# A change to a kernel

A Trainium2 kernel in raw Bass. Each change is traced through the code before it is run; then its result is given, and at the end why.

## The inputs

From the reference program:

~~~python
kernel_name = 'mk_decoder_preln_d1_seqx_r4_1d4873'
~~~

The reference program's inputs, by name, type and shape:

~~~text
x: float32 [8, 256, 256]
ctx_1024: float32 [8, 256, 256]
L0_attn_W_K: float32 [256, 256]
L0_attn_W_V: float32 [256, 256]
L0_attn_W1: float32 [64, 256]
L0_attn_W2: float32 [256, 64]
L0_attn_m1: float32 [64, 256]
L0_attn_m2: float32 [256, 64]
L0_xattn_Wq: float32 [256, 256]
L0_xattn_bq: float32 [256]
L0_xattn_Wk: float32 [256, 256]
L0_xattn_bk: float32 [256]
L0_xattn_Wv: float32 [256, 256]
L0_xattn_bv: float32 [256]
L0_ffn_Wqkv: float32 [6, 256, 3072]
L0_ffn_q_scale: float32 [6, 64]
L0_ffn_k_scale: float32 [6, 64]
L0_ffn_Wo: float32 [6, 1024, 256]
L0_ffn_ln_g: float32 [6, 256]
L0_ffn_ln_b: float32 [6, 256]
L0_ffn_W1: float32 [6, 256, 1364]
L0_ffn_b1: float32 [6, 1364]
L0_ffn_W2: float32 [6, 682, 256]
L0_ffn_b2: float32 [6, 256]
~~~

## The kernel

This version passes the check below. Parts that the changes do not touch are left out, as marked.

~~~python
import concourse.bass as bass
from concourse import mybir
from contextlib import ExitStack
FP32 = mybir.dt.float32
FP32R = mybir.dt.float32r
ALU = mybir.AluOpType
ACT = mybir.ActivationFunctionType
AXIS_X = mybir.AxisListType.X
P = 128
BATCH, TOKENS, DIM = 8, 256, 256
TILES = TOKENS // P
HALVES = DIM // P
MEMORY = 64
DEPTH, HEADS, HEAD_DIM, WINDOW = 6, 16, 64, 64
INNER = HEADS * HEAD_DIM
FFN = int(DIM * 4 * 2 / 3)
FFN_TILES = (FFN + P - 1) // P
FFN_REST = FFN - (FFN_TILES - 1) * P
# ... lines 19 to 23 left out
PAIRS = HEADS // 2
GROUPS = 2
GROUP_HEADS = HEADS // GROUPS
GROUP = GROUP_HEADS * HEAD_DIM
QUAD_HEADS = 4
FULL = FFN - FFN_REST
GATE_REST = 64
REST_AGAIN = GATE_REST - FFN_REST
REST_ROWS = GATE_REST + FFN_REST + FFN_REST - REST_AGAIN
REST_PLACES = ((0, 0, FFN_REST), (1, FFN_REST, GATE_REST), (0, GATE_REST, GATE_REST + FFN_REST), (1, GATE_REST + FFN_REST, REST_ROWS))
# ... lines 34 to 40 stand in the diff
WEIGHT_LOADS = (32, 64, 80, 112, 112, 128)
LAYER_COLS = (HALVES * 3 * GROUP, HALVES * 3 * GROUP, PAIRS * DIM, HALVES * FFN, HALVES * FFN, FFN_TILES * DIM)
COLS_UPTO = [sum(LAYER_COLS[:blk]) for blk in range(len(LAYER_COLS) + 1)]
SLOT_CHUNKS, CHUNK_PIECES = 2, 2
LAYER_CHUNKS = SLOT_CHUNKS * (BATCH - 2)
# ... lines 46 to 101 stand in the diff
def is_filled(n, item):
    kind = item[0]
    if kind in ("unit", "turn"):
# ... lines 105 to 111 stand in the diff
    at, slots = RING_FILLS.index((item, half)), 0
    j = at
    while slots > -3:
        j -= 1
        if j < 0:
            j, slots = j + len(RING_FILLS), slots - 1
        if RING_BANK[j] == RING_BANK[at] and (not isinstance(n, int) or is_filled(n + slots, RING_FILLS[j][0])):
            return n + slots, RING_FILLS[j]
    return None
def wait(eng, semaphore, value):
    if not isinstance(value, int) or value > 0:
        eng.wait_ge(semaphore, value)
def wait_apart(eng, semaphore, value, passed):
    eng.wait_ge(semaphore, value)
    eng.sem_inc(passed, 1)
class Slot:
    def __init__(self, n, layer=0, attend=True, ffn=True, late=True, early=True,
                 late_layer=None, early_layer=None, switch=None, next_batch=None, ffn_batch=None, chunk=None):
        self.n, self.layer, self.attend, self.ffn, self.late, self.early = n, layer, attend, ffn, late, early
# ... lines 131 to 134 left out
        self.last = isinstance(layer, int) and layer == DEPTH - 1
        self.next_batch, self.ffn_batch = next_batch, ffn_batch
    def first_head(self, k):
        return HEADS * self.n + QUAD_HEADS * k
    def does(self, item):
        kind = item[0]
# ... lines 141 to 147 stand in the diff
            return self.late if item[1] else self.early
        if kind == "input":
            return self.early
        return self.ffn
def run_slots(eng, slot):
    slot(Slot(-1, attend=False, ffn=False, late=False, next_batch=0))
# ... lines 154 to 163 left out
    last = DEPTH - 1
    slot(Slot(STEPS - 1, last, early=False, ffn_batch=BATCH - 2))
    slot(Slot(STEPS, last, attend=False, late=False, early=False, ffn_batch=BATCH - 1))
class Weights:
    STAGING = (SLOT_CHUNKS + 1) * CHUNK
    def __init__(self, nc, ctx, D):
        def two(name, shape):
            return [ctx.enter_context(nc.sbuf_tensor(f"{name}{part}", shape, FP32R)) for part in range(2)]
# ... lines 172 to 175 left out
        self.down = two("w_down", [P, FFN_TILES - 1, DIM])
        self.rest = ctx.enter_context(nc.sbuf_tensor("w_rest", [P, DIM], FP32R))
        self.rest_moved = ctx.enter_context(nc.semaphore("w_rest_moved"))
        self.staging = ctx.enter_context(nc.sbuf_tensor("staging", [P, self.STAGING], FP32))
        self.loaded, self.high, self.low = (ctx.enter_context(nc.semaphore(name)) for name in ("w_loaded", "w_high", "w_low"))
        self.raw_loaded, self.chunk_high, self.chunk_low = (ctx.enter_context(nc.semaphore(name))
                                                            for name in ("raw_loaded", "chunk_high", "chunk_low"))
        self.chunk_stored = ctx.enter_context(nc.semaphore("chunk_stored"))
        self.fetched = [ctx.enter_context(nc.semaphore(f"w_fetched{blk}")) for blk in range(len(LAYER_COLS))]
    def staged(self, blk):
# ... lines 186 to 191 left out
        at = 0 if blk == 3 else HALVES * 3 * GROUP - HALVES * FFN
        return self.staging[:, at:at + HALVES * FFN].rearrange("p (k n) -> p k n", k=HALVES)
    def split_views(self, blk):
# ... lines 195 to 199 left out
        if blk < 5:
            pieces = []
            at, rest = (FULL, 2 * FULL + GATE_REST) if blk == 3 else (0, 2 * FULL)
# ... lines 203 to 208 left out
        last, rest = FFN_TILES - 2, s[0:REST_ROWS, FFN_TILES - 1]
        return pieces + [[(s[:, last], self.down[0][:, last], self.down[1][:, last]),
                          (rest, self.rest[0:REST_ROWS], rest.bitcast(FP32R))]]
    def move_rest(self, sp):
        sp.wait_ge(self.low, LAYER_PIECES)
        low = self.staged(len(LAYER_COLS) - 1)[:, FFN_TILES - 1]
# ... lines 215 to 217 left out
    def stage(self, sp, blk):
# ... lines 219 to 227 left out
        elif blk < 5:
            cols = slice(FFN, 2 * FFN) if blk == 3 else slice(0, FFN)
# ... lines 230 to 232 left out
    def split_high(self, act, blk, piece):
# ... lines 234 to 237 left out
    def split_low(self, eng, blk, piece):
        eng.wait_ge(self.high, PIECES_UPTO[blk] + piece + 1)
        for raw, high, low in self.split_views(blk)[piece]:
# ... lines 241 to 266 left out
    def fetch(self, sp, blk, layer):
        sp.wait_ge(self.chunk_stored, layer * (LAYER_CHUNKS * 32) + LAYER_CHUNKS * 32 + 1)
        for part in range(2):
            cols = self.D["w_parts"][layer, part].rearrange("p c n -> p (c n)")[:, COLS_UPTO[blk]:COLS_UPTO[blk + 1]]
# ... lines 271 to 290 left out
        self.D, self.half = D, half
        self.x = [gates[:, TILES * j:TILES * j + TILES, :] for j in range(self.COUNT - 1)] + [res[:]]
        self.st = []
        at = HALVES * 3 * GROUP
# ... lines 295 to 337 left out
def front(nc, T, D, W, N):
    with ExitStack() as ctx:
        def sb(name, shape, dt=FP32):
            return ctx.enter_context(nc.sbuf_tensor(name, shape, dt))
        def sem(name):
            return ctx.enter_context(nc.semaphore(name))
# ... lines 344 to 358 left out
        qT = [sb(f"fqT{j}", [P, HALVES, TOKENS]) for j in range(QUAD)]
# ... lines 360 to 362 left out
        pr = xnT
# ... lines 364 to 372 left out
        bank = [[ctx.enter_context(nc.psum_tensor(f"fb{j}{i}", [P, 2, DIM], FP32)) for i in range(2)]
                for j in range(QUAD - 1)]
# ... lines 375 to 382 left out
        turned, turned_out = sem("f_turned"), sem("f_turned_out")
# ... lines 384 to 387 left out
        score_ready, top, shift = sem("f_score_ready"), sem("f_top"), sem("f_shift")
        probs, inverse = sem("f_probs"), sem("f_inverse")
        probs_turned, probs_out = sem("f_probs_turned"), sem("f_probs_out")
# ... lines 391 to 584 left out
                    pool.tensor_tensor(rstd[j][:], mv[j][:, :, 1], T["half"][:, 0:TILES], ALU.pow).then_inc(root, 1)
# ... lines 586 to 591 left out
        def _(dve):
# ... lines 593 to 629 left out
            for i in range(QUADS):
# ... lines 631 to 650 left out
                for j in range(QUAD):
                    dve.wait_ge(probs, i * QUAD + j + 1)
                    dve.reciprocal(rs[j][:], sm[j][:]).then_inc(inverse, 1)
                def add_cross(j):
                    k = i * QUAD + j
                    dve.wait_ge(cross_ready, k + 1)
                    dve.wait_ge(inverse, k + 1)
# ... lines 658 to 674 left out
def layers(nc, T, D, W, N):
    with ExitStack() as ctx:
        def sb(name, shape, dt=FP32):
            return ctx.enter_context(nc.sbuf_tensor(name, shape, dt))
        def sem(name):
            return ctx.enter_context(nc.semaphore(name))
        w_qkv, w_out, w_up, w_down = W.qkv, W.out, W.up, W.down
        params = sb("params", [P, 2 * FFN_TILES + 2 * HALVES])
        b_down = sb("b_down", [P, DIM])
        qk_scales = sb("qk_scales", [P, 2, 2, HEAD_DIM // 2])
        tables = sb("tables", [P, 4, TILES, HEAD_DIM])
        y_in = T["y_in"]
        xT = [sb(f"xT{s}", [P, HALVES, TOKENS + 2], FP32R) for s in range(2)]
        sums_sq = sb("sums_sq", [P, 4, GROUP_HEADS])
        query_scale = sb("query_scale", [P, TILES, HEADS])
        with_cos = sb("with_cos", [P, 4, GROUP])
        with_sin = sb("with_sin", [P, 4, GROUP])
        qT = sb("qT", [P, PAIRS, TOKENS])
# ... lines 693 to 702 stand in the diff
        ln_mv = sb("ln_mv", [P, TILES, 2])
        ln_rstd = sb("ln_rstd", [P, TILES])
        xn = sb("xn", [P, TILES, DIM])
        xnT = [sb(f"nT{s}", [P, HALVES, TOKENS], FP32R) for s in range(2)]
# ... lines 707 to 714 stand in the diff
        cleared, mid_loaded = sem("cleared"), [sem(f"mid_loaded{g}") for g in range(GROUPS)]
        y_loaded, res_loaded, y_stored = T["y_loaded"], sem("res_loaded"), sem("y_stored")
        input_filled, input_read, input_split = sem("input_filled"), sem("input_read"), sem("input_split")
        unit_filled, unit_read = ([sem(f"{name}{g}") for g in range(GROUPS)] for name in ("unit_filled", "unit_read"))
        turn_filled, turn_read = ([sem(f"{name}{g}") for g in range(GROUPS)] for name in ("turn_filled", "turn_read"))
        squares_summed, floored, parts_ready = sem("squares_summed"), sem("floored"), sem("parts_ready")
# ... lines 721 to 727 stand in the diff
        ln_stated, ln_moments, ln_root, ln_done = sem("ln_stated"), sem("ln_moments"), sem("ln_root"), sem("ln_done")
        ln_floor = sem("ln_floor")
        xn_turned, xn_read, gate_filled, gate_read = sem("xn_turned"), sem("xn_read"), sem("gate_filled"), sem("gate_read")
        value_filled, value_read, rest_read = sem("value_filled"), sem("value_read"), sem("rest_read")
        rest_high, rest_low, rest_moved = sem("rest_high"), sem("rest_low"), sem("rest_moved")
# ... lines 733 to 736 left out
        block = ctx.enter_context(nc.Block())
        ident, mask, half, gates, res = T["ident"], T["mask"], T["half"], T["gates"], T["res"]
        def as_tiles(seq):
            return seq.rearrange("(t p) d -> p t d", p=P)
        def bank(item, half=0):
            return ring[bank_of(item, half)]
        def wide_bank(item):
            return bank(item)[:].rearrange("p (k n) -> p k n", k=2)
# ... lines 745 to 748 left out
        def values_made(m, g):
            return m * 6 + VALUES_DONE[g]
# ... lines 751 to 757 left out
        def _(sp):
            def load_tables(layer):
                wait(sp, parts_ready, layer * (BATCH * ROTATIONS))
                sp.dma_start(tables[:], D["rope"]).then_inc(tables_loaded, 16)
            def load_scales(layer):
                wait(sp, tables_built, layer)
                sp.dma_start(qk_scales[:], D["qk_scales"][layer].rearrange("(a b c) -> a b c", a=2, b=2).unsqueeze(0)
                             .broadcast_to([P, 2, 2, HEAD_DIM // 2])).then_inc(scales_loaded, 16)
            def load_mid(m, g):
                sp.wait_ge(unit_read[g], values_made(m, g))
                cols = slice(g * GROUP, (g + 1) * GROUP)
# ... lines 769 to 777 left out
            def slot(s):
# ... lines 779 to 823 left out
                if s.ffn:
                    sp.wait_ge(rest_high, f + 1)
                    at = 0
# ... lines 827 to 840 left out
                if s.ffn:
                    wait(sp, acc_read, f * 2 + 2 + 1)
# ... lines 843 to 853 left out
        def _(pe):
            PASSES = ((0, 0), (1, 0), (0, 1))
            def bank_free(s, item, half=0):
                before = fill_before(s.n, item, half)
                if before is None:
                    return
                n, (item, half) = before
                kind, f = item[0], n - 1
                if kind == "unit":
                    g, u = item[1:]
                    m = n if g else n + 1
                    if u < 4:
                        pe.wait_ge(parts_ready, rotation(m, g, u))
                    else:
                        pe.wait_ge(unit_read[g], unit_fill(m, g, u))
                elif kind == "turn":
                    g, u = item[1:]
                    pe.wait_ge(turn_read[g], turn_fill(n if g else n + 1, g, u))
                elif kind == "input":
                    pe.wait_ge(input_read, (n + 1) * HALVES + half + 1)
                    pe.wait_ge(input_split, (n + 1) * HALVES + half + 1)
# ... lines 875 to 880 stand in the diff
                    pe.wait_ge(rest_read, f + 1)
                elif kind == "gate":
                    pe.wait_ge(gate_read, f * 3 + item[1] + 1)
                else:
                    pe.wait_ge(value_read, f * 3 + item[1] + 1)
            def dense(s, item):
                n, kind = s.n, item[0]
                f = n - 1
                if kind == "input":
                    m = n + 1
                    pe.wait_ge(y_loaded, m * 16 + 16)
                    for h in range(HALVES):
                        bank_free(s, item, h)
                        for t in range(TILES):
                            last = pe.transpose(bank(item, h)[:, t * P:(t + 1) * P], y_in[:, t, h * P:(h + 1) * P], ident[:])
                        last.then_inc(input_filled, 1)
                elif kind == "unit":
# ... lines 898 to 913 left out
                elif kind == "turn":
# ... lines 915 to 921 left out
                    for p in range(4):
                        cols = slice(p * P, (p + 1) * P)
# ... lines 924 to 944 left out
                elif kind in ("gate", "value"):
# ... lines 946 to 952 left out
                    for k in range(1 if kind == "value" and i == 2 else 2):
                        col = (2 * i + k) * P + (FULL if kind == "gate" else 0)
                        for h in range(HALVES):
                            for a, w in PASSES:
                                last = pe.matmul(wide_bank(item)[:, k, :], w_up[w][:, h, col:col + P], xnT[a][:, h, :],
                                                 start=(h == 0 and (a, w) == PASSES[0]), stop=(h == HALVES - 1 and (a, w) == PASSES[-1]))
                    last.then_inc(gate_filled if kind == "gate" else value_filled, 1)
                elif kind == "down":
# ... lines 961 to 970 left out
                    if i == 2:
                        pe.wait_ge(rest_low, f + 1)
                        pe.wait_ge(rest_moved, f * 32 + 32)
                        for t in range(TILES):
                            last = pe.matmul(acc[:, t, :], rest_parts[0:REST_ROWS, t * P:(t + 1) * P], W.rest[0:REST_ROWS, :],
# ... lines 976 to 1012 stand in the diff
                    pe.matmul(o[:, P:P + WINDOW], v_mid[:, cols], pT[:, P:P + WINDOW], start=True, stop=True)
                for o, cols, pT in heads:
                    pe.matmul(o[:, P + WINDOW:TOKENS], v[:, 1, cols], pT[:, P + WINDOW:TOKENS], start=True, stop=True).then_inc(mixed, 1)
            def slot(s):
                if isinstance(s.n, int) and s.n == -1:
                    pe.wait_ge(W.low, LAYER_PIECES)
                for item in PE_ORDER:
                    if not s.does(item):
# ... lines 1021 to 1031 stand in the diff
                        dense(s, item)
            pe.sem_inc(h_used, 1)
            run_slots(pe, slot)
        @block.scalar
        def _(act):
            def dense(s, item):
                n, kind = s.n, item[0]
                f = n - 1
                if kind == "input":
                    m = n + 1
                    for h in range(HALVES):
                        act.wait_ge(input_filled, m * HALVES + h + 1)
                        act.copy(xT[0][:, h, h:h + TOKENS], bank(item, h)[:, 0:TOKENS]).then_inc(input_read, 1)
                elif kind == "unit":
# ... lines 1046 to 1048 left out
                    if u < 4:
# ... lines 1050 to 1053 left out
                        act.activation(with_sin[:, u, :], bank(item)[:], ACT.Square, scale=1.0 if u % 2 else 1.0 / QK_SCALE).then_inc(unit_read[g], 1)
                    else:
                        wait(act, mixed, m * HEADS - HEADS + GROUP_HEADS * (g + 1) if not (isinstance(m, int) and m == 0) else 0)
                        act.copy(v[:, u - 4, g * GROUP:(g + 1) * GROUP], bank(item)[:]).then_inc(unit_read[g], 1)
                elif kind == "turn":
# ... lines 1059 to 1061 left out
                    wait(act, scores_ready, m * HEADS - HEADS + GROUP_HEADS * (g + 1) if not (isinstance(m, int) and m == 0) else 0)
                    dst = (kT if u % 2 else qT)[:, 4 * g:4 * g + 4, (u // 2) * P:(u // 2 + 1) * P]
                    act.copy(dst, bank(item)[:].rearrange("p (a b) -> p a b", a=4)).then_inc(turn_read[g], 1)
                elif kind == "norm_turn":
                    act.wait_ge(xn_turned, f + 1)
                    act.wait_ge(params_loaded, s.layer * 32 + 32)
                    at = 2 * FFN_TILES
                    for h in range(HALVES):
                        last = act.activation(xn[:, h, :], wide_bank(item)[:, h, :], ACT.Identity, bias=params[:, at + HALVES + h:at + HALVES + h + 1],
                                              scale=params[:, at + h:at + h + 1])
                    last.then_inc(xn_read, 1)
                    act.wait_ge(xn_read, f + 1)
                    act.copy(xnT[0][:], xn[:]).then_inc(xn_high, 1)
                elif kind == "gate":
                    i = item[1]
                    act.wait_ge(gate_filled, f * 3 + i + 1)
                    if i == 0 and isinstance(n, int) and n == 1:
                        act.wait_ge(N.y_stored, N.COUNT * 16)
                    if i == 0:
                        wait(act, h_low, f * 3 + 1)
                    for k in range(2):
                        j = 2 * i + k
                        rows = slice(0, P) if j < FFN_TILES - 1 else slice(GATE_REST, GATE_REST + FFN_REST)
                        last = act.activation(gates[rows, j, :], wide_bank(item)[rows, k, :], ACT.Gelu,
                                              bias=params[rows, FFN_TILES + j:FFN_TILES + j + 1])
                    last.then_inc(gate_read, 1)
                elif kind == "value":
                    i = item[1]
                    act.wait_ge(value_read, f * 3 + i + 1)
                    wait(act, h_used, f * 3 + i + 1)
                    tiles = min(2, FFN_TILES - 1 - 2 * i)
                    act.copy(hT[0][:, 0:tiles, :], gates[:, 2 * i:2 * i + tiles, :]).then_inc(h_high, 1)
                elif kind == "rest_high":
# ... lines 1095 to 1128 stand in the diff
                for item in ACT_ORDER:
# ... lines 1130 to 1136 stand in the diff
                            copy_turned(s, item)
# ... lines 1138 to 1144 stand in the diff
        @block.gpsimd
        def _(pool):
            pool.memset(xn[0:1, 0, P:DIM], 0.0).then_inc(row_cleared, 1)
            for part in range(2):
                pool.memset(xT[part][:, 1, 0:1].bitcast(FP32), 0.0).then_inc(cleared, 1)
            def dense(s, item):
                n, kind = s.n, item[0]
                f = n - 1
                if kind == "rotate":
# ... lines 1154 to 1160 left out
                    if u % 2 == 0:
                        wait(pool, scores_masked, m * HEADS - HEADS + GROUP_HEADS * (g + 1) if not (isinstance(m, int) and m == 0) else 0)
                    if u % 2 == 0:
                        pool.tensor_tensor(query_scale[:, u // 2, g * GROUP_HEADS:(g + 1) * GROUP_HEADS], sums_sq[:, u, :],
                                           half[:, 0:GROUP_HEADS], ALU.pow).then_inc(rotated, 1)
# ... lines 1166 to 1173 left out
                elif kind == "norm_stats":
# ... lines 1175 to 1177 left out
                    pool.tensor_tensor(ln_rstd[:], ln_mv[:, :, 1], half[:, 0:TILES], ALU.pow).then_inc(ln_root, 1)
# ... lines 1179 to 1203 left out
        def _(dve):
            def build_tables(layer):
                dve.wait_ge(scales_loaded, layer * 16 + 16)
                dve.wait_ge(tables_loaded, layer * 16 + 16)
                for part in range(2):
                    scale = qk_scales[:, part].unsqueeze(1).broadcast_to([P, TILES, 2, HEAD_DIM // 2])
# ... lines 1210 to 1214 left out
            def dense(s, item):
# ... lines 1216 to 1223 left out
                elif kind == "rotate":
# ... lines 1225 to 1228 left out
                    made = bank(("unit", g, u))
                    dve.wait_ge(unit_read[g], unit_fill(m, g, u))
                    def heads(ap):
# ... lines 1232 to 1273 left out
                    dve.scalar_tensor_tensor(gates[0:FFN_REST, j, :], wide_bank(("gate", 2))[0:FFN_REST, 1, :], params[0:FFN_REST, j:j + 1],
                                             gates[GATE_REST:GATE_REST + FFN_REST, j, :], ALU.add, ALU.mult).then_inc(rest_read, 1)
# ... lines 1276 to 1284 left out
                elif kind == "low":
# ... lines 1286 to 1290 left out
                elif kind == "rest_low":
                    dve.wait_ge(rest_high, f + 1)
                    dve.tensor_tensor(rest_parts[GATE_REST:GATE_REST + FFN_REST, :], gates[0:FFN_REST, FFN_TILES - 1, :],
                                      rest_parts[0:FFN_REST, :].bitcast(FP32), ALU.subtract).then_inc(rest_low, 1)
                elif kind == "residual":
# ... lines 1296 to 1298 left out
            def mask_scores(s, k, j):
                H = s.first_head(k)
                if j == 0:
# ... lines 1302 to 1332 stand in the diff
                    N.take_stats(dve, N.COUNT - 1)
                    N.aggregate(dve, N.COUNT - 1)
                    for j in range(N.COUNT):
                        N.apply(dve, j)
                for item in DVE_ORDER:
                    if isinstance(s.n, int) and s.n == -1 and item == ("rotate", 0, 0):
                        build_tables(0)
                    if s.switch == "projections" and item == ("rotate", 0, 0):
                        build_tables(s.layer + 1)
                    if s.does(item):
                        kind = item[0]
                        if kind == "mask":
                            mask_scores(s, item[1], item[2])
# ... lines 1346 to 1356 stand in the diff
                        N.add_last(dve, acc)
            for semaphore in (acc_read, xn_low, h_low):
                dve.sem_inc(semaphore, 1)
            run_slots(dve, slot)
def decoder_kernel(nc, D):
    with ExitStack() as ctx:
        T = {
            "ident": ctx.enter_context(nc.sbuf_tensor("ident", [P, P], FP32)),
            "mask": ctx.enter_context(nc.sbuf_tensor("mask", [P, BAND], FP32)),
            "half": ctx.enter_context(nc.sbuf_tensor("half", [P, GROUP_HEADS], FP32)),
            "y_in": ctx.enter_context(nc.sbuf_tensor("y_in", [P, TILES, DIM], FP32)),
            "y_loaded": ctx.enter_context(nc.semaphore("y_loaded")),
        }
        T["acc"] = ctx.enter_context(nc.psum_tensor("acc", [P, TILES, DIM], FP32))
        T["gates"] = ctx.enter_context(nc.sbuf_tensor("gates", [P, FFN_TILES, TOKENS], FP32))
        T["res"] = ctx.enter_context(nc.sbuf_tensor("res", [P, TILES, DIM], FP32))
        W = Weights(nc, ctx, D)
        N = LastNorm(nc, ctx, D, T["gates"], T["res"], W, T["half"])
        front(nc, T, D, W, N)
        layers(nc, T, D, W, N)
def shape_constants():
# ... lines 1378 to 1383 left out
    mask = np.concatenate([band[0:P, 0:P], late], axis=1)
# ... lines 1385 to 1390 left out
    scale = (base[None, :] ** power[:, None]).astype(f32)
# ... lines 1392 to 1397 left out
def kernel(**inputs):
# ... lines 1399 to 1407 left out
    def down_rows(down):
        rest = down[:, FULL:]
        none = np.zeros((len(down), P - REST_ROWS, DIM), down.dtype)
        return np.concatenate([down, rest[:, :REST_AGAIN], rest, rest[:, REST_AGAIN:], none], axis=1)
    def next_weights(qkv, out, up, down):
# ... lines 1413 to 1416 left out
        down = down_rows(down).reshape(layers, FFN_TILES, P, DIM).transpose(0, 2, 1, 3).reshape(layers, P, LAYER_COLS[5])
# ... lines 1418 to 1439 left out
                                  columns(a["L0_ffn_ln_b"])], axis=2),
        "qk_scales": np.concatenate([a["L0_ffn_q_scale"], a["L0_ffn_k_scale"]], axis=1),
# ... lines 1442 to 1448 stand in the diff
    D["w_parts"] = nc.dram_tensor("w_parts_scratch", (DEPTH - 1, 2, P, LAYER_CHUNKS, CHUNK), FP32, kind="Internal").ap()
    for name in ("x2", "y"):
        D[name] = nc.dram_tensor(f"{name}_scratch", (BATCH, TOKENS, DIM), FP32, kind="Internal").ap()
# ... lines 1452 to 1454 left out
~~~

## The check

Each version is built for the chip and then run in the instruction-level simulator with its race detector on. The run must end, and the outputs must be finite and agree with the reference within bounds. A version can fail by a data race, a semaphore race, a deadlock, NaN or inf, wrong values, a read of memory that it has not written, or a refusal by the build. The simulator fills memory that was never written with NaN and refuses most reads of bytes that still belong to an earlier tile.

## Change 1, to the kernel above

~~~diff
--- before.py
+++ after.py
@@ -34,7 +34,7 @@
 W1_COLS = 2 * FULL + P
 BAND = TILES * P
 ROTATIONS = 8
-RING = 4
+RING = 7
 WEIGHT_PIECES = (6, 6, 4, 3, 3, 3)
 LAYER_PIECES = sum(WEIGHT_PIECES)
 PIECES_UPTO = [sum(WEIGHT_PIECES[:blk]) for blk in range(len(WEIGHT_PIECES) + 1)]
@@ -46,56 +46,50 @@
 CHUNK = COLS_UPTO[-1] // LAYER_CHUNKS
 PIECE = CHUNK // CHUNK_PIECES
 PE_ORDER = [
-    ("scores", 0), ("mix", 3), ("unit", 1, 0), ("unit", 1, 1), ("project_out", 0), ("unit", 1, 2), ("unit", 1, 3),
-    ("project_out", 1), ("turn", 1, 0), ("turned", 0, 0), ("turned", 0, 1),
-    ("scores", 1), ("mix", 0), ("turn", 1, 1), ("unit", 1, 4), ("unit", 1, 5), ("turn", 1, 3), ("turned", 1, 0), ("turn", 1, 2),
-    ("input",), ("turned", 1, 1), ("norm_turn",),
-    ("scores", 2), ("mix", 1), ("unit", 0, 0), ("gate", 0), ("gate", 1), ("unit", 0, 1), ("gate", 2), ("value", 0),
-    ("unit", 0, 2), ("turned", 2, 0), ("unit", 0, 3), ("turned", 2, 1),
-    ("scores", 3), ("mix", 2), ("value", 1), ("down", 0), ("unit", 0, 4), ("unit", 0, 5), ("value", 2), ("down", 1),
-    ("turn", 0, 2), ("turn", 0, 1), ("turned", 3, 0), ("turn", 0, 0), ("turn", 0, 3), ("down", 2), ("turned", 3, 1),
+    ("scores", 0),
+    ("scores", 1), ("mix", 2), ("mix", 3), ("unit", 1, 0), ("unit", 1, 1), ("unit", 1, 2), ("unit", 1, 3), ("project_out", 0),
+    ("project_out", 1), ("turned", 0, 0), ("turned", 0, 1), ("turn", 1, 0), ("turned", 1, 0), ("turn", 1, 1), ("turned", 1, 1),
+    ("unit", 1, 4), ("unit", 1, 5), ("turn", 1, 2), ("turn", 1, 3), ("input",),
+    ("scores", 2),
+    ("scores", 3), ("mix", 0), ("mix", 1), ("norm_turn",), ("unit", 0, 0), ("gate", 0), ("gate", 1), ("unit", 0, 1),
+    ("gate", 2), ("value", 0), ("unit", 0, 2), ("turned", 2, 0), ("unit", 0, 3), ("turned", 2, 1), ("value", 1), ("down", 0),
+    ("turned", 3, 0), ("unit", 0, 4), ("turned", 3, 1), ("value", 2), ("down", 1), ("unit", 0, 5), ("turn", 0, 2),
+    ("turn", 0, 1), ("turn", 0, 0), ("turn", 0, 3), ("down", 2),
 ]
 ACT_ORDER = [
-    ("out", 3), ("unit", 1, 0), ("exp", 0, 0), ("unit", 1, 1), ("exp", 0, 1), ("unit", 1, 2), ("unit", 1, 3), ("scale", 0, 1),
-    ("split_high", 0, 0), ("copied", 0, 0), ("split_high", 0, 1), ("copied", 0, 1), ("turn", 1, 0), ("exp", 1, 0),
-    ("exp", 1, 1), ("turn", 1, 1), ("unit", 1, 4), ("unit", 1, 5), ("turn", 1, 3), ("copied", 1, 0), ("turn", 1, 2), ("out", 0),
-    ("input",), ("copied", 1, 1), ("norm_turn",), ("exp", 2, 0), ("unit", 0, 0), ("exp", 2, 1), ("gate", 0), ("unit", 0, 1),
-    ("gate", 1), ("out", 1), ("gate", 2), ("split_high", 1, 0), ("unit", 0, 2), ("copied", 2, 0), ("value", 0), ("rest_high",),
-    ("split_high", 1, 1), ("copied", 2, 1), ("unit", 0, 3), ("exp", 3, 0), ("out", 2), ("value", 1), ("exp", 3, 1),
-    ("scale", 3, 0), ("unit", 0, 4), ("unit", 0, 5), ("value", 2), ("turn", 0, 2), ("turn", 0, 1), ("turn", 0, 0),
-    ("turn", 0, 3), ("copied", 3, 0), ("copied", 3, 1),
+    ("out", 2), ("out", 3), ("unit", 1, 0), ("exp", 0, 0), ("unit", 1, 1), ("exp", 0, 1), ("unit", 1, 2), ("exp", 1, 0),
+    ("unit", 1, 3), ("exp", 1, 1), ("scale", 0, 1), ("copied", 0, 0), ("copied", 0, 1), ("turn", 1, 0), ("copied", 1, 0),
+    ("turn", 1, 1), ("split_high", 0, 0), ("split_high", 0, 1), ("copied", 1, 1), ("unit", 1, 4), ("unit", 1, 5),
+    ("turn", 1, 2), ("turn", 1, 3), ("input",), ("out", 0), ("out", 1), ("norm_turn",), ("unit", 0, 0), ("exp", 2, 0),
+    ("exp", 2, 1), ("exp", 3, 0), ("exp", 3, 1), ("scale", 3, 0), ("gate", 0), ("unit", 0, 1), ("gate", 1), ("gate", 2),
+    ("value", 0), ("unit", 0, 2), ("rest_high",), ("copied", 2, 0), ("unit", 0, 3), ("copied", 2, 1), ("split_high", 1, 0),
+    ("split_high", 1, 1), ("value", 1), ("copied", 3, 0), ("unit", 0, 4), ("copied", 3, 1), ("value", 2), ("unit", 0, 5),
+    ("turn", 0, 2), ("turn", 0, 1), ("turn", 0, 0), ("turn", 0, 3), ("exp_table",),
 ]
 DVE_ORDER = [
-    ("mask", 0, 0), ("mask", 0, 1), ("out", 3), ("rotate", 1, 0), ("rotate", 1, 1), ("scale", 0, 0), ("inverse", 0, 1),
-    ("rotate", 1, 2), ("add_out",), ("rotate", 1, 3), ("mask", 1, 0), ("mask", 1, 1), ("norm_stats",), ("scale", 1, 0),
-    ("scale", 1, 1), ("norm_apply",), ("split_low", 0, 0), ("split_low", 0, 1), ("out", 0), ("input",), ("mask", 2, 0),
-    ("norm_turn",), ("mask", 2, 1), ("scale", 2, 0), ("rotate", 0, 0), ("scale", 2, 1), ("rotate", 0, 1), ("rest",),
-    ("value", 0), ("out", 1), ("rotate", 0, 2), ("low", 0), ("mask", 3, 0), ("rotate", 0, 3), ("value", 1), ("mask", 3, 1),
-    ("inverse", 3, 0), ("low", 1), ("value", 2), ("out", 2), ("rest_low",), ("split_low", 1, 0), ("low", 2), ("scale", 3, 1),
-    ("residual",), ("split_low", 1, 1),
+    ("mask", 0, 0), ("mask", 0, 1), ("mask", 1, 0), ("mask", 1, 1), ("out", 2), ("out", 3), ("rotate", 1, 0), ("rotate", 1, 1),
+    ("scale", 0, 0), ("inverse", 0, 1), ("rotate", 1, 2), ("scale", 1, 0), ("rotate", 1, 3), ("scale", 1, 1), ("add_out",),
+    ("norm_stats",), ("norm_apply",), ("split_low", 0, 0), ("split_low", 0, 1), ("input",), ("mask", 2, 0), ("mask", 2, 1),
+    ("mask", 3, 0), ("mask", 3, 1), ("out", 0), ("out", 1), ("norm_turn",), ("rotate", 0, 0), ("scale", 2, 0), ("scale", 2, 1),
+    ("inverse", 3, 0), ("scale", 3, 1), ("rotate", 0, 1), ("rest",), ("value", 0), ("rotate", 0, 2), ("low", 0), ("rest_low",),
+    ("rotate", 0, 3), ("value", 1), ("low", 1), ("value", 2), ("split_low", 1, 0), ("split_low", 1, 1), ("low", 2),
+    ("residual",),
 ]
 POOL_ORDER = [
-    ("rotate", 1, 0), ("rotate", 1, 1), ("rotate", 1, 2), ("rotate", 1, 3), ("norm_stats",), ("rotate", 0, 0), ("rotate", 0, 1),
-    ("rotate", 0, 2), ("norm_turn",), ("rotate", 0, 3),
+    ("rotate", 1, 0), ("rotate", 1, 1), ("rotate", 1, 2), ("rotate", 1, 3), ("norm_stats",), ("norm_turn",), ("rotate", 0, 0),
+    ("rotate", 0, 1), ("rotate", 0, 2), ("rotate", 0, 3),
 ]
 SHIFT_WIDE = 112
-ODD_FILL = ("turned", 3, 1)
 UNIT_AT, TRANSPOSE_AT = [{}, {}], [{}, {}]
-RING_FILLS, RING_BANK = [], []
-_next = 0
+RING_FILLS = []
 for _item in PE_ORDER:
     if _item[0] in ("unit", "turn"):
         _at = (UNIT_AT if _item[0] == "unit" else TRANSPOSE_AT)[_item[1]]
         _at[_item[2]] = len(_at) + 1
-    if _item[0] in ("unit", "turn", "turned", "input", "norm_turn", "gate", "value"):
-        for _half in range(HALVES if _item[0] == "input" else 1):
-            RING_FILLS.append((_item, _half))
-            if _item == ODD_FILL:
-                RING_BANK.append((_next + RING // 2) % RING)
-            else:
-                RING_BANK.append(_next)
-                _next = (_next + 1) % RING
-assert _next == 0
+    if _item[0] in ("unit", "turn", "turned", "input", "norm_turn", "gate", "value", "scores", "mix"):
+        RING_FILLS += [(_item, _half) for _half in range(2 if _item[0] in ("input", "scores") else 1)]
+assert len(RING_FILLS) % RING == 0
+RING_BANK = [_at % RING for _at in range(len(RING_FILLS))]
 VALUES_DONE = [max(UNIT_AT[g][4], UNIT_AT[g][5]) for g in range(GROUPS)]
 def bank_of(item, half=0):
     return RING_BANK[RING_FILLS.index((item, half))]
@@ -105,7 +99,7 @@
         return 0 <= n < STEPS if item[1] else -1 <= n < STEPS - 1
     if kind == "input":
         return -1 <= n < STEPS - 1
-    if kind == "turned":
+    if kind in ("turned", "scores") or kind == "mix" and item[1] < 2:
         return 0 <= n < STEPS
     return 1 <= n <= STEPS
 def fill_before(n, item, half=0):
@@ -141,7 +135,7 @@
         if kind in ("scores", "mask", "exp", "inverse", "scale", "turned", "copied"):
             return self.attend
         if kind in ("mix", "out"):
-            return self.attend if item[1] < 3 else not (isinstance(self.n, int) and self.n <= 0)
+            return self.attend if item[1] < 2 else not (isinstance(self.n, int) and self.n <= 0)
         if kind in ("split_high", "split_low"):
             return self.chunk is not None
         if kind in ("unit", "rotate", "turn"):
@@ -693,10 +687,10 @@
         kT = sb("kT", [P, PAIRS, TOKENS])
         v = sb("v", [P, TILES, INNER])
         v_mid = sb("v_mid", [P, INNER])
-        shift = sb("shift", [P, QUAD_HEADS, TILES])
-        sums = sb("sums", [P, 4, TILES])
-        probs = sb("probs", [P, 4, BAND])
-        probsT = sb("probsT", [P, QUAD_HEADS, BAND])
+        shift = sb("shift", [P, GROUP_HEADS, TILES])
+        sums = sb("sums", [P, GROUP_HEADS, TILES])
+        probs = sb("probs", [P, GROUP_HEADS, BAND])
+        probsT = sb("probsT", [P, GROUP_HEADS, BAND])
         oT = [sb(f"oT{s}", [P, PAIRS, TOKENS], FP32R) for s in range(2)]
         ln_stats = sb("ln_stats", [P, TILES, HALVES, 6])
         N.st.append(ln_stats[:, :, 0, :])
@@ -707,8 +701,6 @@
         hT = [sb(f"hT{s}", [P, 2, TOKENS], FP32R) for s in range(2)]
         rest_parts = sb("rest_parts", [P, TOKENS], FP32R)
         ring = [ctx.enter_context(nc.psum_tensor(f"ring{i}", [P, GROUP], FP32)) for i in range(RING)]
-        score = [ctx.enter_context(nc.psum_tensor(f"score{i}", [P, GROUP], FP32)) for i in range(2)]
-        mix = ctx.enter_context(nc.psum_tensor("mix", [P, 2, TOKENS], FP32))
         acc = T["acc"]
         w_fetched = W.fetched
         params_loaded, scales_loaded, tables_built = sem("params_loaded"), sem("scales_loaded"), sem("tables_built")
@@ -721,7 +713,7 @@
         query_added = sem("query_added")
         rotated, pool_step, tables_loaded, row_cleared = sem("rotated"), sem("pool_step"), sem("tables_loaded"), sem("row_cleared")
         scores_ready, scores_masked, exp_done = sem("scores_ready"), sem("scores_masked"), sem("exp_done")
-        sums_inverted, probs_scaled = sem("sums_inverted"), [sem(f"probs_scaled{j}") for j in range(2)]
+        sums_inverted, probs_scaled = sem("sums_inverted"), [sem(f"probs_scaled{j}") for j in range(4)]
         probs_turned, probsT_copied, mixed = sem("probs_turned"), sem("probsT_copied"), sem("mixed")
         out_high, out_split = sem("out_high"), sem("out_split")
         attn_projected, acc_read, shifted = sem("attn_projected"), sem("acc_read"), sem("shifted")
@@ -875,6 +867,11 @@
                 elif kind == "turned":
                     k, j = item[1:]
                     pe.wait_ge(probsT_copied, n * HEADS + QUAD_HEADS * k + 2 * j + 2)
+                elif kind == "scores":
+                    pe.wait_ge(scores_masked, n * HEADS + QUAD_HEADS * item[1] + QUAD_HEADS)
+                elif kind == "mix":
+                    k = item[1] if item[1] < 2 else item[1] - 4
+                    pe.wait_ge(out_split, n * PAIRS + 2 * k + 2)
                 elif kind == "norm_turn":
                     pe.wait_ge(xn_read, f + 1)
                 elif kind == "gate" and item[1] == 2:
@@ -976,37 +973,42 @@
                                              start=False, stop=True, skip_group_check=True)
                     last.then_inc(h_used, 1)
             sides = [slice(HEAD_DIM * side, HEAD_DIM * side + HEAD_DIM) for side in range(2)]
-            def quad_scores(s, t, H):
+            def quad_scores(s, item):
+                t = QUAD_HEADS * item[1]
                 if t % GROUP_HEADS == 0:
                     pe.wait_ge(turn_read[t // GROUP_HEADS], s.n * 4 + 4)
-                wait(pe, scores_masked, H)
+                for half in range(2):
+                    bank_free(s, item, half)
                 pe.sem_inc(passed, 1)
                 for k in range(QUAD_HEADS // 2):
                     pair = t // 2 + k
                     for w, first in enumerate((0, 0, WINDOW, P)):
                         for side, rows in enumerate(sides):
                             at = k * BAND + (w // 2) * P
-                            last = pe.matmul(score[side][sides[w % 2], at:at + P], qT[rows, pair, w * WINDOW:(w + 1) * WINDOW],
+                            last = pe.matmul(bank(item, side)[sides[w % 2], at:at + P], qT[rows, pair, w * WINDOW:(w + 1) * WINDOW],
                                              kT[rows, pair, first:first + P], start=True, stop=True)
                             if w == 3:
                                 last.then_inc(scores_ready, 1)
             def turn_pair(s, item):
                 k, j = item[1:]
-                pe.wait_ge(probs_scaled[j], s.n * 4 + k + 1)
+                pe.wait_ge(probs_scaled[2 * (k % 2) + j], s.n * 2 + k // 2 + 1)
                 bank_free(s, item)
                 for side in range(2):
-                    pr = probs[:, 2 * j + side, :]
+                    pr = probs[:, QUAD_HEADS * (k % 2) + 2 * j + side, :]
                     for i in range(TILES):
                         last = pe.transpose(bank(item)[:, (TILES * side + i) * P:(TILES * side + i + 1) * P], pr[:, i * P:(i + 1) * P], ident[:])
                     last.then_inc(probs_turned, 1)
-            def quad_mix(n, t, H, Q):
+            def quad_mix(s, item):
+                n, k = s.n, item[1] if item[1] < 2 else item[1] - 4
+                t = (QUAD_HEADS * k) % HEADS
                 if t % GROUP_HEADS == 0:
-                    pe.wait_ge(unit_read[t // GROUP_HEADS], values_made(n, t // GROUP_HEADS))
-                    pe.wait_ge(mid_loaded[t // GROUP_HEADS], n * 32 + 32)
-                pe.wait_ge(probsT_copied, H + QUAD_HEADS)
-                wait(pe, out_split, Q)
-                heads = [(mix[sides[k % 2], k // 2, :], slice((t + k) * HEAD_DIM, (t + k + 1) * HEAD_DIM), probsT[:, k, :])
-                         for k in range(QUAD_HEADS)]
+                    m = n if k >= 0 else n - 1
+                    pe.wait_ge(unit_read[t // GROUP_HEADS], values_made(m, t // GROUP_HEADS))
+                    pe.wait_ge(mid_loaded[t // GROUP_HEADS], m * 32 + 32)
+                    pe.wait_ge(probsT_copied, s.first_head(k) + GROUP_HEADS)
+                bank_free(s, item)
+                heads = [(wide_bank(item)[sides[h % 2], h // 2, :], slice((t + h) * HEAD_DIM, (t + h + 1) * HEAD_DIM),
+                          probsT[:, t % GROUP_HEADS + h, :]) for h in range(QUAD_HEADS)]
                 for o, cols, pT in heads:
                     pe.matmul(o[:, 0:P], v[:, 0, cols], pT[:, 0:P], start=True, stop=True)
                 for o, cols, pT in heads:
@@ -1021,11 +1023,9 @@
                         continue
                     kind = item[0]
                     if kind == "scores":
-                        k = item[1]
-                        quad_scores(s, QUAD_HEADS * k, s.first_head(k))
+                        quad_scores(s, item)
                     elif kind == "mix":
-                        k = item[1] if item[1] < 3 else -1
-                        quad_mix(s.n, (QUAD_HEADS * k) % HEADS, s.first_head(k), s.n * PAIRS + 2 * k)
+                        quad_mix(s, item)
                     elif kind == "turned":
                         turn_pair(s, item)
                     else:
@@ -1095,34 +1095,37 @@
                     act.wait_ge(rest_read, f + 1)
                     wait(act, h_used, f * 3 + 1)
                     act.copy(rest_parts[0:FFN_REST, :], gates[0:FFN_REST, FFN_TILES - 1, :]).then_inc(rest_high, 1)
-            def exp(H, j):
-                for k in (2 * j, 2 * j + 1):
-                    act.wait_ge(scores_masked, H + k + 1)
+            def exp(s, k, j):
+                H, at = s.first_head(k), QUAD_HEADS * (k % 2)
+                for h in (2 * j, 2 * j + 1):
+                    act.wait_ge(scores_masked, H + h + 1)
                     for i in range(TILES):
                         cols = slice(i * P, (i + 1) * P)
-                        last = act.activation(probs[:, k, cols], probs[:, k, cols], ACT.Exp,
-                                              bias=shift[:, k, i:i + 1], scale=-1.0, accum_out=sums[:, k, i:i + 1])
+                        last = act.activation(probs[:, at + h, cols], probs[:, at + h, cols], ACT.Exp,
+                                              bias=shift[:, at + h, i:i + 1], scale=-1.0, accum_out=sums[:, at + h, i:i + 1])
                     last.then_inc(exp_done, 1)
             def scale_probs(s, k, j):
-                H = s.first_head(k)
+                H, at = s.first_head(k), QUAD_HEADS * (k % 2)
                 act.wait_ge(sums_inverted, H + 2 * j + 2)
-                for h in (2 * j, 2 * j + 1):
+                for h in (at + 2 * j, at + 2 * j + 1):
                     for i in range(TILES):
                         cols = slice(i * P, (i + 1) * P)
                         last = act.activation(probs[:, h, cols], probs[:, h, cols], ACT.Copy, scale=sums[:, h, i:i + 1])
-                last.then_inc(probs_scaled[j], 1)
+                last.then_inc(probs_scaled[2 * (k % 2) + j], 1)
             def copy_turned(s, item):
                 k, j = item[1:]
                 H = s.first_head(k)
                 act.wait_ge(probs_turned, H + 2 * j + 2)
-                wait(act, mixed, H)
-                act.copy(probsT[:, 2 * j:2 * j + 2, :].rearrange("p a b -> p (a b)"), bank(("turned", k, j))[:]).then_inc(probsT_copied, 2)
-            def copy_out(s, k):
+                wait(act, mixed, s.first_head(k - k % 2))
+                at = QUAD_HEADS * (k % 2) + 2 * j
+                act.copy(probsT[:, at:at + 2, :].rearrange("p a b -> p (a b)"), bank(("turned", k, j))[:]).then_inc(probsT_copied, 2)
+            def copy_out(s, item):
+                k = item[1] if item[1] < 2 else item[1] - 4
                 pair = (2 * k) % PAIRS
                 act.wait_ge(mixed, s.first_head(k) + QUAD_HEADS)
                 if pair == 0:
                     wait(act, attn_projected, s.n)
-                act.copy(oT[0][:, pair:pair + 2, :], mix[:]).then_inc(out_high, 2)
+                act.copy(oT[0][:, pair:pair + 2, :], wide_bank(("mix", item[1]))).then_inc(out_high, 2)
             def slot(s):
                 if isinstance(s.n, int) and s.n == -1:
                     act.wait_ge(cleared, 2)
@@ -1130,7 +1133,7 @@
                     if s.does(item):
                         kind = item[0]
                         if kind == "exp":
-                            exp(s.first_head(item[1]), item[2])
+                            exp(s, item[1], item[2])
                         elif kind == "split_high":
                             W.chunk_split_high(act, s.layer, s.chunk, item[1], item[2])
                         elif kind == "copied":
@@ -1138,7 +1141,7 @@
                         elif kind == "scale":
                             scale_probs(s, item[1], item[2])
                         elif kind == "out":
-                            copy_out(s, item[1] if item[1] < 3 else -1)
+                            copy_out(s, item)
                         else:
                             dense(s, item)
             run_slots(act, slot)
@@ -1302,31 +1305,33 @@
                     if k % 2 == 0:
                         dve.wait_ge(rotated, s.n * ROTATIONS + 4 * (k // 2) + 4)
                     dve.wait_ge(scores_ready, H + QUAD_HEADS)
-                    wait(dve, probs_turned, H)
-                for h in (2 * j, 2 * j + 1):
+                    wait(dve, probs_turned, H - QUAD_HEADS)
+                for side in range(2):
                     dve.sem_inc(passed, 1)
-                    head, at = QUAD_HEADS * k + h, (h // 2) * BAND
+                    made, h = bank(("scores", k), side), QUAD_HEADS * (k % 2) + 2 * j + side
+                    head, at = QUAD_HEADS * k + 2 * j + side, j * BAND
                     for i, (a, b) in enumerate(((0, P), (P, BAND))):
-                        last = dve.tensor_tensor_reduce(out=probs[:, h, a:b], in0=score[h % 2][:, at + a:at + b], in1=mask[:, a:b],
+                        last = dve.tensor_tensor_reduce(out=probs[:, h, a:b], in0=made[:, at + a:at + b], in1=mask[:, a:b],
                                                         scale=query_scale[:, i, head:head + 1], scalar=3e38,
                                                         op0=ALU.add, op1=ALU.min, accum_out=shift[:, h, i:i + 1])
                     last.then_inc(scores_masked, 1)
-            def invert_sums(H, j):
-                pair = slice(2 * j, 2 * j + 2)
-                dve.wait_ge(exp_done, H + 2 * j + 2)
-                dve.reciprocal(sums[:, pair, :], sums[:, pair, :]).then_inc(sums_inverted, 2)
+            def invert_sums(s, k, j):
+                at = QUAD_HEADS * (k % 2) + 2 * j
+                dve.wait_ge(exp_done, s.first_head(k) + 2 * j + 2)
+                dve.reciprocal(sums[:, at:at + 2, :], sums[:, at:at + 2, :]).then_inc(sums_inverted, 2)
             def scale_probs(s, k, j):
-                H = s.first_head(k)
-                invert_sums(H, j)
-                dve.wait_ge(sums_inverted, H + 2 * j + 2)
-                for h in (2 * j, 2 * j + 1):
+                at = QUAD_HEADS * (k % 2) + 2 * j
+                invert_sums(s, k, j)
+                dve.wait_ge(sums_inverted, s.first_head(k) + 2 * j + 2)
+                for h in (at, at + 1):
                     for i, (a, b) in enumerate(((0, P), (P, BAND))):
                         last = dve.tensor_scalar(probs[:, h, a:b], probs[:, h, a:b], sums[:, h, i:i + 1], None, ALU.mult)
-                last.then_inc(probs_scaled[j], 1)
-            def split_out(s, k):
+                last.then_inc(probs_scaled[2 * (k % 2) + j], 1)
+            def split_out(s, item):
+                k = item[1] if item[1] < 2 else item[1] - 4
                 pair = (2 * k) % PAIRS
                 dve.wait_ge(out_high, s.n * PAIRS + 2 * k + 2)
-                dve.tensor_tensor(oT[1][:, pair:pair + 2, :], mix[:], oT[0][:, pair:pair + 2, :].bitcast(FP32),
+                dve.tensor_tensor(oT[1][:, pair:pair + 2, :], wide_bank(("mix", item[1])), oT[0][:, pair:pair + 2, :].bitcast(FP32),
                                   ALU.subtract).then_inc(out_split, 2)
             def slot(s):
                 if isinstance(s.n, int) and s.n == 0:
@@ -1346,11 +1351,11 @@
                         elif kind == "scale":
                             scale_probs(s, item[1], item[2])
                         elif kind == "inverse":
-                            invert_sums(s.first_head(item[1]), item[2])
+                            invert_sums(s, item[1], item[2])
                         elif kind == "split_low":
                             W.chunk_split_low(dve, s.layer, s.chunk, item[1], item[2])
                         elif kind == "out":
-                            split_out(s, item[1] if item[1] < 3 else -1)
+                            split_out(s, item)
                         else:
                             dense(s, item)
                     if isinstance(s.n, int) and s.n == -1 and item == ("input",):
@@ -1442,7 +1447,7 @@
     }
     arrays.update(shape_constants())
     arrays = {k: np.ascontiguousarray(v) for k, v in arrays.items()}
-    nc = bacc.Bacc("TRN2", target_bir_lowering=False, num_devices=1)
+    nc = bacc.Bacc("TRN2", target_bir_lowering=False, num_devices=1, dynamic_dma_scratch_size=1024)
     D = {name: nc.dram_tensor(f"in_{name}", v.shape, mybir.dt.from_np(v.dtype), kind="ExternalInput").ap()
          for name, v in arrays.items()}
     D["out"] = nc.dram_tensor("out", (BATCH, TOKENS, DIM), FP32, kind="ExternalOutput").ap()
~~~

### Trace

1. The hunks, in order.
- `RING` goes from 4 to 7.
- All five order lists are rewritten. `ACT_ORDER` gains `("exp_table",)`, and `ODD_FILL` goes.
- Ring fills now include `scores` (two halves) and `mix`. `is_filled` covers them.
- `does`: `mix`/`out` items 2 and 3 now belong to the next slot.
- `shift`, `sums`, `probs` and `probsT` double to 8 heads. PSUM tensors `score` and `mix` are removed.
- `probs_scaled` becomes four semaphores. `bank_free` gains `scores` and `mix` cases.
- The PE, ACT and DVE attention helpers are re-indexed by `k % 2`.
- `dynamic_dma_scratch_size=1024` is added.

2. Fill count and PSUM. There are 12 units, 8 turns, 8 turned, 2 input, 1 norm_turn, 3 gates, 3 values, 8 scores halves and 4 mixes: 49 = 7·7, so the assert holds. Seven ring banks of 512 fp32 plus `acc` (2·256 fp32) make eight 2 KiB banks, which is what the Trainium skill's page on PSUM gives per partition.

3. Banks by fill index mod 7:
- scores0 b0,b1; scores1 b2,b3; mix2 b4; mix3 b5; unit10 b6; units 11–13 b0–b2.
- turned00 b3; turned01 b4; turn10 b5; turned10 b6; turn11 b0; turned11 b1; units 14, 15 b2,b3; turns 12, 13 b4,b5; input b6,b0.
- scores2 b1,b2; scores3 b3,b4; mix0 b5; mix1 b6; norm_turn b0; unit00 b1; gates 0, 1 b2,b3; unit01 b4; gate2 b5; value0 b6.
- unit02 b0; turned20 b1; unit03 b2; turned21 b3; value1 b4; turned30 b5; unit04 b6; turned31 b0; value2 b1; unit05 b2; turns 02, 01, 00, 03 b3–b6.

4. Does each new release wait cover the last reader? Scores are read only by DVE masks, which add one per head: quad k needs 16n+4k+4, as written. Mix is read by ACT, then by DVE after `out_high`. `out_split` grows by 2 in the order out2, out3, out0, out1, giving 8n−2, 8n, 8n+2, 8n+4. The wait `n * PAIRS + 2 * k + 2` with k = −2, −1, 0, 1 gives the same numbers, so no bank is refilled under a reader.

5. Edge slots. At n = −1, unit04 (b6) skips value0 and mix1 as unfilled and lands on input0, which is filled. At n = 0, scores0 half 1 (b1) skips value2 and turned20 and reaches unit00 of slot −1, m = 0. At n = 1, value2 of slot 0 is skipped for turned20. The gate line tests `isinstance(n, int) and n == 1`, so slot 1 is an integer slot and gets this filtering. The loop lines of `run_slots` are left out.

6. `probs` reuse. Mask k waits `probs_turned` at 16n+4k−4, the end of quad k−2, which used the same half. For n=0, k=0 the value is −4 and is skipped; for k=3 it is 16n+8, after quad 1. `shift` and `sums` follow, since turning a quad comes after its scaling, which comes after its exp.

7. `probsT` reuse. `copy_turned` waits `mixed` at `first_head(k - k % 2)`: 16n for k=0,1 (after mix2 and mix3 of this slot), 16n+8 for k=2,3 (after mix0 and mix1). The mix wait exists only at the first quad of a group: 16n+8 for k=0, 16n for k=−2. Each covers both quads, so the second needs none.

8. Can two engines' increments meet the wrong `probs_scaled` wait? Index 1 gets ACT (0,1) and DVE (2,1). The latter follows mask 2, which waits until `probs_turned` is 16n+4, after PE passed the wait for (0,1). Index 2 gets DVE (1,0) and ACT (3,0); mask 3 waits 16n+8 likewise. Next slot, mask 0 waits 16n+12 and mask 1 waits 16n+16. Counts `n * 2 + k // 2 + 1` are 2n+1, then 2n+2. Every pair is ordered.

9. Late mixes and `v`. mix2 in slot n uses m = n−1: `unit_read[1]` at 6(n−1)+6 and `mid_loaded[1]` at 32(n−1)+32. ACT's unit 1,4 of m = n waits `mixed` at 16n, after mix3. Unit 0,4 of m = n+1 waits 16n+8, after mix1. The waits inside `load_mid` are left out. For `oT`, out 0 of slot n−1 waits `attn_projected` at n−1, so pairs 4–7 rewritten in slot n have been projected.

10. `kT`/`qT`: the group 0 turn in slot n waits `scores_ready` at 16n+8 (scores 0 and 1); group 1 waits 16n. ACT takes group 0 turns as 2,1,0,3, the PE order, so `TRANSPOSE_AT` counts hold. Units run 0..5 in both groups.

11. Deadlock, first half. DVE does all four masks of quads 0 and 1, then outs; they need only PE scores and the previous slot's turned 3. Units 11–13 wait on those masks. turned00 needs scale 0,0 after rotate 1,1, whose unit ACT reads before exp 0,1. turned01 needs ACT scale 0,1, fed by inverse 0,1, ahead of rotate 1,2. turned11 (b1) needs rotate 1,2, and unit14 (b2) needs rotate 1,3; both precede DVE scale 1,1. No cycle.

12. Second half. ACT's scale 3,0 stands before gate 0. It needs inverse 3,0, behind rotate 0,0, whose unit 0,0 ACT has already read. DVE `rest` follows rotate 0,1 and needs gate 2; ACT reaches it without DVE's later items. value 1 on ACT needs `h_used` from down 0, which follows low 0, and low 0 precedes DVE's value 1. value 2 needs down 1, after low 1. PE's unit 0,5 waits rotate 0,3 for its bank and stands behind value 2 and down 1. `rest_low` moved up waits `rest_high`, which waits for `rest_read` and `h_used`, so `rest_parts` is free. Pool's norm_turn moved before rotate 0,0; its lines are left out, but norm_turn also precedes unit 0,0 on ACT and rotate 0,0 on DVE.

13. What does `("exp_table",)` do? `does` returns `self.ffn`, and the dispatch falls to `dense`. Its chain has no such branch and ends with `rest_high`, so the item emits nothing.

14. Operands. `wide_bank(item)[sides[h % 2], h // 2, :]` is 64 partitions by 256 columns inside one bank. Each mix matmul is its own `start=True, stop=True` group on disjoint columns, so cleared bits cost nothing, as the skill's PSUM rules say. The two sides of one quad's scores use different row halves and still go to two banks, so within a quad the row tiles do not collide. DVE mask and split each have one PSUM input.

15. Space. Growth is 2·4096 + 2·32 = 8256 bytes per partition, set against scratch cut to 1024 bytes. The Trainium skill puts that scratch at 16 KiB per partition for SWDGE rings. The total cannot be formed; the layer DMAs printed go out on `sp`, outside those rings.

16. Forecast: no fault stands. The riskiest new access is mask k overwriting a half of `probs`, closed by `wait(dve, probs_turned, H - QUAD_HEADS)`. What risk remains lies in the unseen `sp` slot order and the space total. A pass is expected.

Verdict before the run: it passes the check (chance of passing: 83 in 100).

### Result

The version passed the check.

## Why change 1 passed

A near version failed with a semaphore race:

~~~text
SemaphoreRace: DVE (I-18795) increments semaphore 198:probs_scaled1 from 1 to 2 and is not ordered after PE (I-2556)'s wait for it >= 1, which can be met by Activation (I-12778) (incremented it to 1) and also by this update: on hardware the wait may pass after either.
~~~

From that version to this one:

~~~diff
--- before.py
+++ after.py
@@ -714,5 +714,5 @@
         rotated, pool_step, tables_loaded, row_cleared = sem("rotated"), sem("pool_step"), sem("tables_loaded"), sem("row_cleared")
         scores_ready, scores_masked, exp_done = sem("scores_ready"), sem("scores_masked"), sem("exp_done")
-        sums_inverted, probs_scaled = sem("sums_inverted"), [sem(f"probs_scaled{j}") for j in range(2)]
+        sums_inverted, probs_scaled = sem("sums_inverted"), [sem(f"probs_scaled{j}") for j in range(4)]
         probs_turned, probsT_copied, mixed = sem("probs_turned"), sem("probsT_copied"), sem("mixed")
         out_high, out_split = sem("out_high"), sem("out_split")
@@ -992,5 +992,5 @@
             def turn_pair(s, item):
                 k, j = item[1:]
-                pe.wait_ge(probs_scaled[j], s.n * 4 + k + 1)
+                pe.wait_ge(probs_scaled[2 * (k % 2) + j], s.n * 2 + k // 2 + 1)
                 bank_free(s, item)
                 for side in range(2):
@@ -1112,5 +1112,5 @@
                         cols = slice(i * P, (i + 1) * P)
                         last = act.activation(probs[:, h, cols], probs[:, h, cols], ACT.Copy, scale=sums[:, h, i:i + 1])
-                last.then_inc(probs_scaled[j], 1)
+                last.then_inc(probs_scaled[2 * (k % 2) + j], 1)
             def copy_turned(s, item):
                 k, j = item[1:]
@@ -1327,5 +1327,5 @@
                     for i, (a, b) in enumerate(((0, P), (P, BAND))):
                         last = dve.tensor_scalar(probs[:, h, a:b], probs[:, h, a:b], sums[:, h, i:i + 1], None, ALU.mult)
-                last.then_inc(probs_scaled[j], 1)
+                last.then_inc(probs_scaled[2 * (k % 2) + j], 1)
             def split_out(s, item):
                 k = item[1] if item[1] < 2 else item[1] - 4
~~~

The change lets DVE mask quad k+1 before quad k is turned: `wait(dve, probs_turned, H - QUAD_HEADS)` in place of `H`. That is where one semaphore per `j` breaks, because quads k and k+1 may now be scaled by two engines in no fixed order, without PE's wait for quad k between them.

For j=1, ACT scales quad 0 (`("scale", 0, 1)`) and DVE scales quad 1 (`("scale", 1, 1)`). With `probs_scaled[j]`, PE waits for `s.n * 4 + k + 1`, which is 1 at n=0, k=0. DVE's mask for quad 1 needs only `probs_turned` at 0, so its increment is not held behind PE's wait; nor is it held behind ACT's increment, since ACT's `("exp", 1, 1)` comes before its `("scale", 0, 1)`. That is the message: DVE raises `probs_scaled1` from 1 to 2, unordered after PE's wait for >= 1, which Activation's increment was meant to meet.

The passing version indexes by `2 * (k % 2) + j`. Index 1 now takes only quads 0 and 2. DVE's increment for quad 2 follows mask 2, whose wait is `probs_turned` at 16n+4, reached only after PE passed its wait for (0,1). The waits become `s.n * 2 + k // 2 + 1`: 2n+1, then 2n+2. The rule, that a wait must not be met by an unordered second increment, is in the message.

On a chip. No chip run of this version is shown, and a pass in the simulator leaves that open.

The trace in hindsight. The forecast was right. Step 8 decided it: it asked whether two engines' increments could meet one `probs_scaled` wait and closed it with the mask waits, recounted as 16n+4 and 16n+8 for quads 2 and 3, and 16n+12 and 16n+16 for the next slot's masks 0 and 1. Some steps contain slips, and those named here do not touch the verdict. Step 1 counts five order lists where the diff rewrites four: PE, ACT, DVE and Pool. Step 9 says that the waits inside `load_mid` are left out, but its first, `sp.wait_ge(unit_read[g], values_made(m, g))`, is printed; only the lines after it are unseen. Step 11 says that the masks of quads 0 and 1 need only PE scores and the previous slot's turned 3, but mask 0 also waits for Pool's `rotated` at 8n+4. Step 14 puts the mix matmuls on disjoint columns, but heads 2i and 2i+1 share columns and differ in partition halves; those are different quadrants, so its conclusion stands. Step 12 leaves Pool's norm_turn lines unseen, and step 15 has no space total. The pass settles what was unseen for the build and simulator only.

To carry over. When a change lets a producer run one group further ahead, check every counting semaphore that two engines increment: each later increment must be ordered after the wait for the earlier count or after the increments which that wait counted, or the groups need separate semaphores.
